# A change to a kernel

A Trainium2 kernel in raw Bass. Each change is traced through the code before it is run; then its result is given, and at the end why.

## The inputs

From the reference program:

~~~python
kernel_name = 'mk_seq_preln_d4_jaxref_r8_8ac91a'
~~~

The reference program's inputs, by name, type and shape:

~~~text
L0_attn_x: float32 [1, 2048, 128]
L0_attn_ln1_g: float32 [128]
L0_attn_ln1_b: float32 [128]
L0_attn_in_proj_w: float32 [128, 512]
L0_attn_conv_w: float32 [256, 1, 4]
L0_attn_conv_b: float32 [256]
L0_attn_x_proj_w: float32 [256, 40]
L0_attn_dt_proj_w: float32 [8, 256]
L0_attn_dt_proj_b: float32 [256]
L0_attn_A_log: float32 [256, 16]
L0_attn_D: float32 [256]
L0_attn_out_proj_w: float32 [256, 128]
L0_attn_ln2_g: float32 [128]
L0_attn_ln2_b: float32 [128]
L0_attn_ffn_w1: float32 [128, 512]
L0_attn_ffn_b1: float32 [512]
L0_attn_ffn_w2: float32 [512, 128]
L0_attn_ffn_b2: float32 [128]
L0_ffn_gate_w: float32 [128, 8]
L0_ffn_gate_b: float32 [8]
L0_ffn_w1: float32 [8, 128, 512]
L0_ffn_b1: float32 [8, 512]
L0_ffn_w2: float32 [8, 512, 128]
L0_ffn_b2: float32 [8, 128]
L1_attn_Wq: float32 [128, 128]
L1_attn_bq: float32 [128]
L1_attn_Wk: float32 [128, 128]
L1_attn_bk: float32 [128]
L1_attn_Wv: float32 [128, 128]
L1_attn_bv: float32 [128]
L1_attn_gamma: float32 [1]
L1_ffn_router_w: float32 [8, 128]
L1_ffn_w_gate: float32 [8, 128, 512]
L1_ffn_w_up: float32 [8, 128, 512]
L1_ffn_w_down: float32 [8, 512, 128]
L2_attn_Wq: float32 [128, 128]
L2_attn_bq: float32 [128]
L2_attn_Wk: float32 [128, 128]
L2_attn_bk: float32 [128]
L2_attn_Wv: float32 [128, 128]
L2_attn_bv: float32 [128]
L2_attn_Wo: float32 [128, 128]
L2_attn_bo: float32 [128]
L2_ffn_gate_w: float32 [128, 8]
L2_ffn_gate_b: float32 [8]
L2_ffn_w1: float32 [8, 128, 128]
L2_ffn_b1: float32 [8, 128]
L2_ffn_w2: float32 [8, 128, 128]
L2_ffn_b2: float32 [8, 128]
L2_ffn_w3: float32 [8, 128, 128]
L2_ffn_b3: float32 [8, 128]
L3_attn_w_qkv: float32 [128, 384]
L3_attn_w_o: float32 [128, 128]
L3_ffn_w1_w: float32 [512, 128]
L3_ffn_w1_s: float32 [512]
L3_ffn_w2_w: float32 [512, 128]
L3_ffn_w2_s: float32 [512]
L3_ffn_h1_w: float32 [512, 512]
L3_ffn_h1_s: float32 [512]
L3_ffn_h2_w: float32 [512, 512]
L3_ffn_h2_s: float32 [512]
L3_ffn_w3_w: float32 [128, 512]
L3_ffn_w3_s: float32 [128]
~~~

## The kernel

This version passes the check below. Parts that the changes do not touch are left out, as marked.

~~~python
from contextlib import ExitStack
import concourse.bass as bass
from concourse import mybir
F32 = mybir.dt.float32
BF16 = mybir.dt.bfloat16
U32 = mybir.dt.uint32
ALU = mybir.AluOpType
ACT = mybir.ActivationFunctionType
AX = mybir.AxisListType
ENGINE = mybir.EngineType
EVERY_ENGINE = [ENGINE.PE, ENGINE.Activation, ENGINE.Pool, ENGINE.DVE, ENGINE.SP]
P = 128
CT = 4
CW = CT * P
# ... lines 15 to 18 left out
class Core:
    def __init__(self, nc, ctx, t):
        self.nc, self.ctx, self.t = nc, ctx, t
        self.N = t["x"].shape[0]
        self.T = self.N // P
        self.C = self.T // CT
        self.E = t["moe0_gate_w"].shape[1]
        self.L = 0
        self.bank = [ctx.enter_context(nc.psum_tensor(f"bank{i}", [P, 512], F32)) for i in range(8)]
        self.X = self.sb("X", [P, self.T, P])
        self.xnT = self.sb("xnT", [P, self.N])
# ... lines 30 to 36 left out
        self.ident = self.sb("ident", [P, P])
# ... lines 38 to 49 left out
        self.ln_ev = self.sem("ln_ev")
        ROWS = (self.E * self.T + self.E) * P
        self.REGION, self.ROW = self.N, P + 2
        self.tri = self.sb("tri", [P, P], BF16)
        self.onesb = self.sb("onesb", [P, P], BF16)
        self.each = self.sb("each", [P, self.E])
        self.first_row = self.sb("first_row", [P, self.E])
        self.step = self.sb("step", [P, max(self.T, self.E + 2 * self.T)])
        self.token = self.sb("token", [P, 2, self.T], U32)
        self.blank = self.sb("blank", [P, 2 * self.E, self.ROW])
        self.slots = {n: nc.dram_tensor(f"{n}_slots", [ROWS, self.ROW], F32).ap() for n in ("moe0", "moe1")}
        self.answers = {n: nc.dram_tensor(f"{n}_answers", [2 * self.N + 2 * self.E * P, P], F32).ap()
                        for n in ("moe0", "moe1")}
# ... lines 63 to 66 left out
    def fill(self, sp):
        sp.wait_ge(self.made_blank, 1)
        E, REGION = self.E, self.REGION
# ... lines 70 to 75 left out
    def sb(self, name, shape, dt=F32, ctx=None):
        return (ctx or self.ctx).enter_context(self.nc.sbuf_tensor(name, shape, dt))
    def sem(self, name):
        handle = self.nc.alloc_semaphore(name=name)
        self.part_sems.append(handle)
        return handle
# ... lines 82 to 88 left out
    def norm_stats(self, h, X=None):
        v = self.nc.vector
        X = self.X if X is None else X
        tiles, done = self.sweeps[h], self.Q + h + 1
# ... lines 93 to 102 left out
    def norm_rows(self, L0, c, X=None, keep=None):
        v = self.nc.vector
        X = self.X if X is None else X
        if c < 2:
            v.wait_ge(self.ln_rs, self.Q + c + 1)
        if L0 + c >= 2 and keep is None:
            v.wait_ge(self.ln_tr, L0 + c - 1)
        for i in range(CT):
            n = c * CT + i
            dst = self.xn[:, (L0 + c) % 2, i, :] if keep is None else keep[:, n, 0:P]
            last = v.tensor_scalar(dst, X[:, n, :], self.meanvar[:, n, 0:1],
                                   self.rstd[:, n:n + 1], ALU.subtract, ALU.mult)
        last.then_inc(self.ln_xn, 1)
    def norm_vector(self, L0, X=None, keep=None):
        for h in range(len(self.sweeps)):
            self.norm_stats(h, X)
        for c in range(self.C):
            self.norm_rows(L0, c, X, keep)
    def norm_pow(self, h):
        tiles = self.sweeps[h]
# ... lines 123 to 129 left out
    def norm_tensor(self, L, bank=None, kept=None):
        pe = self.nc.tensor
        pe.wait_ge(self.ln_xn, L + 1)
        behind = 0 if bank is not None else 1
        if L > behind:
            pe.wait_ge(self.ln_ev, L - behind)
        dst = self.norm_bank(L) if bank is None else bank
        for i in range(CT):
            last = pe.transpose(dst[:, i * P:(i + 1) * P], self.xn[:, L % 2, i, :] if kept is None else kept[:, i, 0:P],
                                self.ident[:])
        last.then_inc(self.ln_tr, 1)
    def norm_bank(self, L):
        return self.bank[6 + L % 2]
    def norm_scalar(self, L, dst):
        self.nc.scalar.wait_ge(self.ln_tr, L + 1)
        self.nc.scalar.activation(dst, self.norm_bank(L)[:], ACT.Copy).then_inc(self.ln_ev, 1)
# ... lines 146 to 148 left out
def mamba(k):
    nc, t, N, C, T = k.nc, k.t, k.N, k.C, k.T
# ... lines 151 to 153 left out
    R = t["dt_proj_w"].shape[0]
    FB = t["ffn_w1"].shape[1] // P
    KC = t["conv_wT"].shape[0]
    PAD = KC - 1
    BC = 2 * NS
    assert H == 2 and BC == 32 and R <= 32
    bank = k.bank
    tmp = ExitStack()
    sb = lambda name, shape, dt=F32: k.sb(name, shape, dt, tmp)
    cols = lambda c: slice(c * CW, (c + 1) * CW)
    tiles_of = lambda c: slice(c * CT, (c + 1) * CT)
    def wait(engine, sem, count):
        if count > 0:
            engine.wait_ge(sem, count)
    with tmp:
# ... lines 169 to 217 left out
        with nc.Block() as block:
# ... lines 219 to 243 left out
            def _(pool):
# ... lines 245 to 250 left out
                g.affine_select(out=k.ident[:], in_=k.ident[:], compare_op=ALU.not_equal, fill=1.0, base=0,
                                pattern=[[-1, P]], channel_multiplier=1).then_inc(c_id, 1)
# ... lines 253 to 266 left out
                def select(part):
                    g.affine_select(out=sel[:], in_=sel[:], compare_op=ALU.not_equal, fill=1.0, base=-32 * part,
                                    pattern=[[-1, BC], [0, P]], channel_multiplier=1).then_inc(m_sel, 1)
                    pool.wait_ge(m_sel, part)
                def add_bias(c):
                    pool.wait_ge(s_xo, c + 1)
                    xt = k.X[:, tiles_of(c), :]
                    g.tensor_tensor(xt, xt, w2b[:, None, :].to_broadcast([P, CT, P]), ALU.add).then_inc(s_xb, 1)
# ... lines 275 to 279 left out
                g.memset(k.onesb[:], 1.0)
                g.memset(k.tri[:], 1.0).then_inc(c_more, 1)
                add_bias(0)
# ... lines 283 to 289 stand in the diff
                g.iota(k.blank[:, :, P].bitcast(U32), pattern=[[P, 2 * k.E]], base=2 * k.N, channel_multiplier=1)\
                    .then_inc(k.made_blank, 1)
# ... lines 292 to 393 left out
            def _(pe):
# ... lines 395 to 400 left out
                def turn(c):
                    if c == 0:
                        pe.wait_ge(c_id, 1)
                    pe.wait_ge(s_xn, c + 1)
                    wait(pe, s_tev, c)
                    for i in range(CT):
                        last = nc.tensor.transpose(bank[7][:, i * P:(i + 1) * P], k.xn[:, c % 2, i, :], k.ident[:])
                    last.then_inc(s_tr, 1)
# ... lines 409 to 418 left out
                def gate(c):
                    wait(pe, s_zev, H * c)
                    for hh in range(H):
                        nc.tensor.matmul(bank[2 + hh][:], inw[:, DI + hh * P:DI + (hh + 1) * P],
                                         xpad[:, PAD + c * CW:PAD + (c + 1) * CW], start=True, stop=True).then_inc(s_z, 1)
# ... lines 424 to 461 left out
                def take_turned(c):
                    act.wait_ge(s_tr, c + 1)
                    nc.scalar.activation(xpad[:, PAD + c * CW:PAD + (c + 1) * CW], bank[7][:], ACT.Identity, bias=b1[:],
                                         scale=g1[:]).then_inc(s_tev, 1)
# ... lines 466 to 538 left out
        hT = [dtx[:].rearrange("p h n -> p (h n)")[:, b * FB * CW:(b + 1) * FB * CW].rearrange("p (f w) -> p f w", f=FB)
              for b in range(2)]
# ... lines 541 to 543 left out
        with nc.Block() as block:
# ... lines 545 to 575 left out
                def turn(c):
                    pe.wait_ge(f_xn, c + 1)
                    if c == 0:
                        pe.wait_ge(q_dBx, U)
                    wait(pe, f_tev, c)
                    for i in range(CT):
                        last = nc.tensor.transpose(b_bank[:, i * P:(i + 1) * P], k.xn[:, c % 2, i, :], k.ident[:])
                    last.then_inc(f_tr, 1)
# ... lines 584 to 639 left out
                def take_turned(c):
                    act.wait_ge(f_tr, c + 1)
                    nc.scalar.activation(k.xnT[:, cols(c)], b_bank[:], ACT.Identity, bias=b2[:], scale=g2[:])\
                        .then_inc(f_tev, 1)
# ... lines 644 to 658 left out
            def _(dve):
# ... lines 660 to 665 left out
                def gated(c):
                    dve.wait_ge(q_yc, H * (c + 1))
                    v.tensor_tensor(yT[:], yT[:], sz[:, :, cols(c)], ALU.mult).then_inc(q_yg, 1)
                def residual(c):
                    dve.wait_ge(o_mm, c + 1)
                    xt = x1[:, tiles_of(c), :]
# ... lines 672 to 714 left out
                def add_x1(c):
                    xt = k.X[:, tiles_of(c), :]
                    v.tensor_tensor(xt, xt, x1[:, tiles_of(c), :], ALU.add).then_inc(f_x, 1)
                def add_ffn(c):
                    dve.wait_ge(f_x, c + 1)
                    dve.wait_ge(f_y, c + 1)
                    xt = k.X[:, tiles_of(c), :]
# ... lines 722 to 761 left out
def top_two(k, dve, act_sem, src, top, ti, tf, s):
    nc = k.nc
    for i in range(k.T):
        last = nc.vector.max(top[:, i, :], src[:, i, :])
    last.then_inc(s, 1)
    dve.wait_ge(s, act_sem + 1)
    for i in range(k.T):
        last = nc.vector.max_index(ti[:, i, :], top[:, i, :], src[:, i, :])
    last.then_inc(s, 1)
    dve.wait_ge(s, act_sem + 2)
    nc.vector.tensor_copy(tf[:], ti[:, :, 0:2]).then_inc(s, 1)
def experts(k, name, gated):
    nc, t, C, T, E = k.nc, k.t, k.C, k.T, k.E
    L0, bank, pre = k.L, k.bank, name
    F = t[pre + "_w1"].shape[2]
# ... lines 777 to 810 stand in the diff
        mine = sb("mine", [P, NT])
        whoi, basei = sb("whoi", [P, NT], U32), sb("basei", [P, NT], U32)
# ... lines 813 to 837 stand in the diff
                for dst, src in gates:
                    sp.dma_start(dst, src).then_inc(g_w, 16)
                for dst, src in weights:
                    sp.dma_start(dst, src).then_inc(s_w, 16)
            @block.gpsimd
# ... lines 843 to 890 stand in the diff
                        last.then_inc(s_ct, 1)
                        pe.wait_ge(s_cc, 3 + c)
                        if c >= 2:
                            pe.wait_ge(s_bx, c - 1)
                        for i in range(CT):
                            last = nc.tensor.matmul(bank[6 + c % 2][:, i * P:(i + 1) * P], combT[:, c * CT + i, :], bd[:],
# ... lines 897 to 899 left out
            def _(dve):
                v = nc.vector
                n = 0
                def step(ins):
                    nonlocal n
# ... lines 905 to 946 stand in the diff
                step(v.tensor_copy(ends[:, 0:1], tiles[:, 0:1]))
                for e in range(1, E):
                    step(v.tensor_tensor(ends[:, e:e + 1], ends[:, e - 1:e], tiles[:, e:e + 1], ALU.add))
                at = k.step[:, 0:NT]
                step(v.tensor_tensor(past[:], every(ends, NT), at[:, :, None].to_broadcast([P, NT, E]), ALU.is_le))
                step(v.tensor_tensor(used[:], past[:], every(tiles, NT), ALU.mult))
# ... lines 953 to 959 left out
                v.tensor_copy(whoi[:], mine[:])
                v.tensor_copy(basei[:], base[:]).then_inc(s_table, 1)
                if not gated:
                    m = 0
                    def also(ins):
                        nonlocal m
# ... lines 966 to 994 stand in the diff
            if i >= 0:
                engine.wait_ge(s_out[i % NY], 16 * (i // NY + 1))
        def values(engine, table, i, top_value):
            reason = "counted up to the number of tiles, and the expert is held below their number"
            return nc.values_load_multi_w_load_instructions(
                table[0:1, i:min(i + GROUP, NT)], engines=[engine], min_val=0, max_val=top_value,
                skip_runtime_bounds_check_because=reason)[1]
        with nc.Block() as block:
            @block.sync
            def _(sp):
                sp.wait_ge(s_sent, 16 * 2 * T)
                for i in range(NT):
                    if i % GROUP == 0:
                        rows_of = values(ENGINE.SP, basei, i, slots.shape[0] - P)
                    sent_out(sp, i - NB)
                    sp.dma_start(xg[:, i % NB, :], slots[bass.ds(rows_of[i % GROUP], P), :]).then_inc(s_ld[i % NB], 16)
                for i in range(NT - NY, NT):
# ... lines 1012 to 1020 stand in the diff
            def _(pool):
                for i in range(NT):
                    pool.wait_ge(s_yw, i + 1)
                    index = xg[:, i % NB, P:P + 1].bitcast(U32)
                    nc.gpsimd.indirect_dma_start(answers, bass.IndirectOffsetOnAxis(index, 0), yw[:, i % NY, :], None)\
                        .then_inc(s_out[i % NY], 16)
            @block.tensor
            def _(pe):
                experts_of = {}
                def turn_x(i):
                    loaded(pe, i)
                    wait(pe, s_xT, i)
# ... lines 1033 to 1119 stand in the diff
                        weigh(i - 1)
                def both(c):
# ... lines 1122 to 1128 stand in the diff
                for c in range(C):
                    if c + 1 < C:
                        both(c + 1)
                    onto_x(c)
def linear(k):
    nc, t, C, T = k.nc, k.t, k.C, k.T
    L0, bank = k.L, k.bank
    EPSA = 1e-6
    tmp = ExitStack()
    sb = lambda n, shape, dt=F32: k.sb("lin_" + n, shape, dt, tmp)
    sem = lambda n: k.sem("lin_" + n)
    with tmp:
        wqk, bqk, wv = sb("wqk", [P, 2 * P]), sb("bqk", [1, 2 * P]), sb("wv", [P, P])
        bv, gam = sb("bv", [P, 1]), sb("gam", [P, 1])
        rows = sb("rows", [P, T, P + 4])
# ... lines 1144 to 1151 left out
        lw, s_g, s_p, s_v, s_m, s_h = (sem(n) for n in ("w", "g", "pow", "v", "m", "half"))
        s_o, s_x, s_row = sem("o"), sem("x"), sem("row")
        s_S, s_S1, s_T, s_TQ, s_r, s_rs = (sem(n) for n in ("gram", "gram_taken", "T", "T_taken", "r", "r_steps"))
        with nc.Block() as block:
            @block.sync
            def _(sp):
                with nc.allow_non_contiguous_dma(reason="small weights"):
                    for dst, src in ((wqk[:, 0:P], t["lin_wqT"]), (wqk[:, P:2 * P], t["lin_wkT"]), (wv[:], t["lin_wv"]),
# ... lines 1160 to 1163 left out
                        sp.dma_start(dst, src).then_inc(lw, 16)
# ... lines 1165 to 1178 left out
            def _(pe):
# ... lines 1180 to 1190 left out
                for a in range(2):
                    at = slice((1 - a) * P, (2 - a) * P)
# ... lines 1193 to 1275 left out
def deep(k):
    nc, t, C, T, E = k.nc, k.t, k.C, k.T, k.E
    L0, bank = k.L, k.bank
    RING, PROBS, COMB, START = 12, 8, 11, 12
    PARTS3 = 3 * E
    IND = 32
    tmp = ExitStack()
    sb = lambda n, shape, dt=F32: k.sb("deep_" + n, shape, dt, tmp)
    sem = lambda n: k.sem("deep_" + n)
    units = E * C
    with tmp:
        gw, gb = sb("gw", [P, E]), sb("gb", [E, 1])
        w1, w2, w3 = (sb(n, [P, E, P]) for n in ("w1", "w2", "w3"))
        c1, c2, c3 = (sb(n, [P, E]) for n in ("c1", "c2", "c3"))
        lg = sb("lg", [E, k.N])
        mxs, mx, sm = sb("mxs", [E, C]), sb("mx", [E, 1]), sb("sm", [E, 1])
        pr, top, ti = sb("pr", [P, T, E]), sb("top", [P, T, E]), sb("ti", [P, T, E], U32)
        tf = sb("tf", [P, T, 2])
        pick = [sb(f"pick{j}", [P, T, E]) for j in range(2)]
# ... lines 1295 to 1299 left out
        h1, h2 = sb("h1", [P, 2, CW]), sb("h2", [P, 2, CW])
# ... lines 1301 to 1307 left out
            sem(n) for n in ("lg", "lge", "mx", "ex", "scaled", "pt", "top", "cb", "ct", "cte"))
        s_a, s_ae, s_b, s_be, s_y, s_ye, s_sp, s_pd, s_v, s_vs, s_vt, s_vte, s_o, s_x = (
            sem(n) for n in ("a", "ae", "b", "be", "y", "ye", "spread", "prod", "v", "vsteps", "vt", "vte", "o", "x"))
        mat = lambda n: t[n].rearrange("e p o -> p e o")
        col = lambda n: t[n].rearrange("e p -> p e")
        def wait(engine, sem, count):
            if count > 0:
                engine.wait_ge(sem, count)
# ... lines 1316 to 1344 left out
                def turn(c):
                    k.norm_tensor(L0 + c, bank[7])
                def gate(c):
                    if c == 0:
                        pe.wait_ge(g_w, 32)
                    wait(pe, s_lge, c)
                    nc.tensor.matmul(bank[6][0:E, :], gw[:], xT(c), start=True, stop=True).then_inc(s_lg, 1)
# ... lines 1352 to 1424 left out
                def take_turned(c):
                    act.wait_ge(k.ln_tr, L0 + c + 1)
                    nc.scalar.activation(k.xnT[:, c * CW:(c + 1) * CW], bank[7][:], ACT.Copy).then_inc(k.ln_ev, 1)
# ... lines 1428 to 1431 left out
                def exponentials():
                    act.wait_ge(s_mx, 2)
                    nc.scalar.activation(lg[:], lg[:], ACT.Exp, bias=mx[:], accum_out=sm[:]).then_inc(s_ex, 1)
# ... lines 1435 to 1490 left out
                def step(ins):
                    nonlocal n
                    n += 1
                    ins.then_inc(s_cb, 1)
                    dve.wait_ge(s_cb, n)
# ... lines 1496 to 1548 left out
def softmax_mixer(k, name, windowed):
    nc, t, C, T = k.nc, k.t, k.C, k.T
    bank = k.bank
    HEADS, HD = 16, P // 16
# ... lines 1553 to 1561 left out
    sb = lambda n, shape, dt=F32: k.sb(f"{name}_{n}", shape, dt, tmp)
    sem = lambda n: k.sem(f"{name}_{n}")
# ... lines 1564 to 1572 left out
        place = None if windowed else sb("place", [P, 2])
# ... lines 1574 to 1617 left out
        L0 = k.L
        def wait(engine, sem, count):
            if count > 0:
                engine.wait_ge(sem, count)
# ... lines 1622 to 1637 left out
            def turn(pe, y, src, n, done):
                pe.wait_ge(s_sp, 4 * y + 4)
                if y < 2:
                    pe.wait_ge(s_const, y + 1)
                    if not windowed:
                        pe.wait_ge(s_place, y + 1)
                for g in range(G):
                    last = nc.tensor.transpose(bf16_bank(n)[:, g * P:(g + 1) * P],
                                               src[y % 2][:, 2 * g:2 * g + 2].rearrange("p h s d -> p (h s d)"),
                                               k.identb[:])
                last.then_inc(done, 1)
# ... lines 1649 to 1797 left out
            def take_turned(act, c):
                act.wait_ge(k.ln_tr, L0 + c + 1)
                nc.scalar.activation(k.xnT[:, c * CW:(c + 1) * CW], bank[7][:], ACT.Copy).then_inc(k.ln_ev, 1)
# ... lines 1801 to 1976 left out
                def step(ins):
                    nonlocal n
                    n += 1
                    ins.then_inc(s_bi, 1)
                    pool.wait_ge(s_bi, n)
# ... lines 1982 to 2063 left out
def split_in_parts(k, pool, y, qk, qp, kp, left, s_sp, first=True):
    g = k.nc.gpsimd
    HEADS, HD = qk.shape[2], qk.shape[3]
    count = 5 if first else 4
    wide = lambda a, n: a[:, :, None, :].to_broadcast([P, HEADS, n, HD])
# ... lines 2069 to 2084 left out
def all_keys(k, name, b, tmp):
    nc, T, bank = k.nc, k.T, k.bank
    HEADS, HD = 16, P // 16
    G, ROWS = HEADS // 2, 6 * HD + 4
    unit = lambda n: [2 * (4 * (n // 2) + m) + n % 2 for m in range(4)]
    sb = lambda n, shape, dt=F32: k.sb(f"{name}_all_{n}", shape, dt, tmp)
    sem = lambda n: k.sem(f"{name}_all_{n}")
# ... lines 2092 to 2099 left out
    flat = lambda a: a.rearrange("p g q -> p (g q)")
# ... lines 2101 to 2104 left out
        sem(n) for n in ("bias", "xs", "qkv", "raw", "split", "kt", "qt", "ev", "ks", "s", "tile_max", "mx", "mp", "mt",
                         "q2", "kv", "t", "ex", "pv", "osb", "to_q", "rec", "on", "to_d", "onT", "proj", "x"))
# ... lines 2107 to 2140 left out
            def step(ins):
                nonlocal n
                n += 1
                ins.then_inc(s_bi, 1)
                pool.wait_ge(s_bi, n)
# ... lines 2146 to 2267 left out
def ffn3(k):
    nc, t, C = k.nc, k.t, k.C
    L0, bank = k.L, k.bank
    F = t["f3_w1"].shape[1]
    FB = F // P
    tmp = ExitStack()
    sb = lambda n, shape, dt=F32: k.sb("f3_" + n, shape, dt, tmp)
    sem = lambda n: k.sem("f3_" + n)
    with tmp:
# ... lines 2277 to 2281 left out
        sg = sb("sg", [P, 2, CW])
# ... lines 2283 to 2285 left out
        lw, s_ab, s_sg, s_a, s_m, s_g, s_y, s_ys, s_x = (
            sem(n) for n in ("w", "ab", "sg", "a", "m", "g", "y", "ys", "x"))
# ... lines 2288 to 2314 left out
        with nc.Block() as block:
# ... lines 2316 to 2368 left out
            def _(dve):
# ... lines 2370 to 2372 left out
                with dve.Fori(0, C // 2) as it:
# ... lines 2374 to 2381 left out
                    for b in range(2):
                        q = it * 2 + b
                        dve.wait_ge(s_y, q + 1)
                        v.tensor_tensor(ys[:], bank[b][:].rearrange("p (i d) -> p i d", i=CT),
                                        s3[:, None, :].to_broadcast([P, CT, P]), ALU.mult).then_inc(s_ys, 1)
                        dve.wait_ge(s_ys, q + 3)
                        xt = k.X[:, bass.ds(q * CT, CT), :]
                        v.tensor_tensor(xt, xt, ys[:], ALU.add).then_inc(s_x, 1)
                        dve.wait_ge(s_x, q + 1)
def store(k, out):
    with k.nc.Block() as block:
        @block.sync
        def _(sp):
            sp.dma_start(out.rearrange("(t p) d -> p t d", p=P), k.X[:]).then_inc(k.stored, 16)
            sp.wait_ge(k.stored, 16)
# ... lines 2397 to 2414 left out
NAMES = {
# ... lines 2416 to 2418 left out
    "conv_wT": ("L0_attn_conv_w", lambda a: a.reshape(a.shape[0], a.shape[2]).T),
    "conv_b": ("L0_attn_conv_b", None), "x_proj_w": ("L0_attn_x_proj_w", None),
    "dt_proj_w": ("L0_attn_dt_proj_w", None), "dt_proj_b": ("L0_attn_dt_proj_b", None),
    "A_log": ("L0_attn_A_log", None), "D": ("L0_attn_D", None), "out_proj_w": ("L0_attn_out_proj_w", None),
    "ln2_g": ("L0_attn_ln2_g", None), "ln2_b": ("L0_attn_ln2_b", None),
# ... lines 2424 to 2430 stand in the diff
    "lin_gamma": ("L1_attn_gamma", None),
    "moe1_gate_w": ("L1_ffn_router_w", lambda a: a.T), "moe1_w1": ("L1_ffn_w_gate", None),
# ... lines 2433 to 2447 left out
def rotary_table(np, n, half, base=10000.0):
# ... lines 2449 to 2451 left out
def kernel(**inputs):
# ... lines 2453 to 2462 left out
    shape = inputs["L0_attn_x"].shape
# ... lines 2464 to 2469 left out
~~~

## The check

Each version is built for the chip and then run in the instruction-level simulator with its race detector on. The run must end, and the outputs must be finite and agree with the reference within bounds. A version can fail by a data race, a semaphore race, a deadlock, NaN or inf, wrong values, a read of memory that it has not written, or a refusal by the build. The simulator fills memory that was never written with NaN and refuses most reads of bytes that still belong to an earlier tile. The race detector takes semaphore waits and drains, with what follows from them, as order. Queue order serves between TensorE's matmuls and transposes, except in the row-tile case below; on another engine it does not order a compute instruction's write after an earlier compute instruction's read, whatever the distance. It also counts as data races, when nothing orders them, two engines on one PSUM bank and 32-partition quadrant, reads included; two matmuls from different row tiles of one tiling mode into one bank and quadrant; and two Pool instructions in which different Q7 cores both read or both write the same 16 partitions, the cores being counted from each operand's start partition. A wait on an engine's compute instruction covers its earlier compute instructions. Most reads of SBUF or PSUM bytes last written under another tensor's name are refused, padding included.

## Change 1, to the kernel above

~~~diff
--- before.py
+++ after.py
@@ -283,7 +283,7 @@
                 g.iota(k.each[:], pattern=[[1, k.E]], base=0, channel_multiplier=0, **exact)
                 g.iota(k.first_row[:], pattern=[[k.REGION, k.E]], base=0, channel_multiplier=0, **exact)
                 g.iota(k.step[:], pattern=[[1, k.step.shape[1]]], base=0, channel_multiplier=0, **exact)
-                g.iota(k.token[:], pattern=[[k.N, 2], [P, T]], base=0, channel_multiplier=1)
+                g.iota(k.token[:], pattern=[[k.N, 2], [1, T]], base=0, channel_multiplier=T)
                 pool.wait_ge(c_more, 1)
                 g.affine_select(out=k.tri[:], in_=k.tri[:], compare_op=ALU.is_gt, fill=0.0, base=0, pattern=[[1, P]],
                                 channel_multiplier=-1)
@@ -777,34 +777,36 @@
     FB = F // P
     ROW = k.ROW
     NT = 2 * T + E - 1
-    NB, NY, GROUP = 12, 6, 13
+    NB, NY, NH, GROUP = 12, 6, 3, 13
     slots, answers = k.slots[name], k.answers[name]
     tmp = ExitStack()
     sb = lambda n, shape, dt=F32: k.sb(f"{name}_{n}", shape, dt, tmp)
     sem = lambda n: k.sem(f"{name}_{n}")
+    def wait(engine, sem, count):
+        if count > 0:
+            engine.wait_ge(sem, count)
     with tmp:
         gw = sb("gw", [P, E])
         gb = None if gated else sb("gb", [P, E])
         wa = sb("wa", [P, E, F])
         wu = sb("wu", [P, E, F]) if gated else None
         wd = sb("wd", [P, E, FB, P])
-        ba = None if gated else sb("ba", [P, E, F])
+        ba = None if gated else sb("ba", [P, E, FB])
         bd = None if gated else sb("bd", [E, P])
         comb = None if gated else sb("comb", [P, T, E])
         combT = None if gated else sb("combT", [E, T, P])
-        lg = sb("lg", [P, T, E])
-        top = sb("top", [P, T, E])
-        ti = sb("ti", [P, T, E], U32)
-        tf = sb("tf", [P, T, 2])
+        place = None if gated else [sb(f"place{j}", [P, T, E]) for j in range(2)]
+        lg, top = sb("lg", [P, T, E]), sb("top", [P, T, E])
+        ti, tf = sb("ti", [P, T, E], U32), sb("tf", [P, T, 2])
         ex, den = sb("ex", [P, T]), sb("den", [P, T])
         pick = [sb(f"pick{j}", [P, T, E]) for j in range(2)]
-        picked = sb("picked", [P, T, E])
         pickedb = sb("pickedb", [P, T, E], BF16)
-        total, totalb = sb("total", [P, E]), sb("totalb", [P, E], BF16)
+        here, before = sb("here", [P, C, E]), sb("before", [P, C + 1, E], BF16)
         rank = sb("rank", [P, T, E])
-        place = [sb(f"place{j}", [P, T, E]) for j in range(2)]
+        at_j = [sb(f"at{j}", [P, CT, E]) for j in range(2)]
         slotf = sb("slotf", [P, 2, T])
-        slot = sb("slot", [P, 2 * T], U32)
+        slot = sb("slot", [P, 2, T], U32)
+        total = sb("total", [P, E])
         over, tiles, ends = sb("over", [P, E, T]), sb("tiles", [P, E]), sb("ends", [P, E])
         past, used = sb("past", [P, NT, E]), sb("used", [P, NT, E])
         who, gone, left, base = (sb(n, [P, NT]) for n in ("who", "gone", "left", "base"))
@@ -813,25 +815,27 @@
         rows = [sb(f"rows{j}", [P, T, ROW]) for j in range(2)]
         xg = sb("xg", [P, NB, ROW])
         xgT = sb("xgT", [P, 2, P])
-        sg = sb("sg", [P, 2, F]) if gated else None
-        h = sb("h", [P, 2, F])
-        hT = sb("hT", [P, 2, FB, P])
+        wac = sb("wac", [P, 2, F])
+        wuc = sb("wuc", [P, 2, F]) if gated else None
+        h1 = sb("h1", [P, 2, F])
+        hT = sb("hT", [P, NH, FB, P])
         yw = sb("yw", [P, NY, P])
         back = sb("back", [P, C, 2, CT, P])
         g_w, g_mm, g_top, g_ex = sem("gate_w"), sem("gate_mm"), sem("gate_top"), sem("gate_ex")
-        s_w, s_v, s_rank, s_rows, s_same, s_slot, s_table, s_sent = (
-            sem(n) for n in ("weights", "routing", "rank", "rows", "same_rows", "slot", "table", "sent"))
+        s_w, s_v, s_pick, s_rank, s_id, s_share, s_same, s_slot, s_table, s_sent = (
+            sem(n) for n in ("weights", "routing", "picked", "rank", "ids", "shares", "same_rows", "slot", "table", "sent"))
+        s_den = sem("difference")
         s_ct, s_cc, s_bo, s_bx = (sem(n) for n in ("comb_turned", "comb_copied", "bias_out", "bias_added"))
         weights = [(wa[:], t[pre + "_w1"].rearrange("e p f -> p e f"))]
         if gated:
             weights.append((wu[:], t[pre + "_wu"].rearrange("e p f -> p e f")))
         else:
-            weights.append((ba[:].rearrange("p e f -> p (e f)"),
-                            t[pre + "_b1"].rearrange("e f -> (e f)").partition_broadcast(P)))
+            weights.append((ba[:], t[pre + "_b1T"]))
         weights.append((wd[:], t[pre + "_w2"].rearrange("e (f p) d -> p e f d", p=P)))
         gates = [(gw[:], t[pre + "_gate_w"])]
         if not gated:
             gates += [(gb[:], t[pre + "_gate_b"].partition_broadcast(P)), (bd[:], t[pre + "_b2"])]
+        of = lambda c: slice(c * CT, (c + 1) * CT)
         with nc.Block() as block:
             @block.sync
             def _(sp):
@@ -843,48 +847,71 @@
             def _(pool):
                 k.norm_pool()
                 pool.wait_ge(k.filled, 16 * k.FILLS)
-                pool.wait_ge(s_rows, 3)
-                pool.wait_ge(s_same, C)
-                pool.wait_ge(s_slot, 1)
-                for i in range(T):
-                    for j in range(2):
-                        index = slot[:, j * T + i:j * T + i + 1]
-                        nc.gpsimd.indirect_dma_start(slots, bass.IndirectOffsetOnAxis(index, 0), rows[j][:, i, :], None)\
-                            .then_inc(s_sent, 16)
+                pool.wait_ge(s_id, 2)
+                for c in range(C):
+                    pool.wait_ge(s_same, c + 1)
+                    pool.wait_ge(s_share, 2 * (c + 1))
+                    pool.wait_ge(s_slot, c + 1)
+                    for i in range(c * CT, (c + 1) * CT):
+                        for j in range(2):
+                            index = slot[:, j, i:i + 1]
+                            nc.gpsimd.indirect_dma_start(slots, bass.IndirectOffsetOnAxis(index, 0), rows[j][:, i, :], None)\
+                                .then_inc(s_sent, 16)
             @block.scalar
             def _(act):
+                def take_turned(c):
+                    k.norm_scalar(L0 + c, k.xnT[:, c * CW:(c + 1) * CW])
+                    nc.scalar.activation(rows[1][:, of(c), 0:P], rows[0][:, of(c), 0:P], ACT.Copy).then_inc(s_same, 1)
+                def exponentials(c):
+                    act.wait_ge(s_den, c + 1)
+                    nc.scalar.activation(ex[:, of(c)], den[:, of(c)], ACT.Exp).then_inc(g_ex, 1)
+                take_turned(0)
                 for c in range(C):
-                    k.norm_scalar(L0 + c, k.xnT[:, c * CW:(c + 1) * CW])
-                    tiles = slice(c * CT, (c + 1) * CT)
-                    nc.scalar.activation(rows[1][:, tiles, 0:P], rows[0][:, tiles, 0:P], ACT.Copy).then_inc(s_same, 1)
-                act.wait_ge(s_v, 2)
-                nc.scalar.activation(ex[:], den[:], ACT.Exp).then_inc(g_ex, 1)
+                    if c + 1 < C:
+                        take_turned(c + 1)
+                    exponentials(c)
             @block.tensor
             def _(pe):
-                turn = lambda c: k.norm_tensor(L0 + c, kept=rows[0][:, c * CT:(c + 1) * CT, :])
+                def turn(c):
+                    k.norm_tensor(L0 + c, kept=rows[0][:, of(c), :])
+                def gate(c):
+                    pe.wait_ge(k.ln_ev, L0 + c + 1)
+                    for i in range(c * CT, (c + 1) * CT):
+                        last = nc.tensor.matmul(bank[1 + c % 2][:, (i % CT) * E:(i % CT + 1) * E], k.xnT[:, i * P:(i + 1) * P],
+                                                gw[:], start=True, stop=True)
+                    last.then_inc(g_mm, 1)
+                def ranks(c):
+                    pe.wait_ge(s_pick, c + 1)
+                    dst = bank[3 + c % 2][:, 0:CT * E]
+                    flat = pickedb[:, of(c), :].rearrange("p t e -> p (t e)")
+                    nc.tensor.matmul(dst, k.tri[:], flat, start=True, stop=False)
+                    nc.tensor.matmul(dst.rearrange("p (t e) -> p t e", e=E), k.onesb[:],
+                                     before[:, c, None, :].to_broadcast([P, CT, E]), start=False, stop=False)
+                    for i in range(1, CT):
+                        last = nc.tensor.matmul(dst[:, i * E:CT * E], k.onesb[:], flat[:, 0:(CT - i) * E], start=False,
+                                                stop=(i == CT - 1))
+                    last.then_inc(s_rank, 1)
                 pe.wait_ge(g_w, 16 * len(gates))
                 turn(0)
+                turn(1)
+                gate(0)
                 for c in range(C):
+                    if c + 2 < C:
+                        turn(c + 2)
                     if c + 1 < C:
-                        turn(c + 1)
-                    pe.wait_ge(k.ln_ev, L0 + c + 1)
-                    for i in range(c * CT, (c + 1) * CT):
-                        last = nc.tensor.matmul(bank[5][:, i * E:(i + 1) * E], k.xnT[:, i * P:(i + 1) * P], gw[:],
-                                                start=True, stop=True)
-                last.then_inc(g_mm, 1)
-                pe.wait_ge(s_v, 8)
-                flat = pickedb[:].rearrange("p t e -> p (t e)")
-                nc.tensor.matmul(bank[4][:, 0:T * E], k.tri[:], flat, start=True, stop=False)
-                for i in range(1, T):
-                    last = nc.tensor.matmul(bank[4][:, i * E:T * E], k.onesb[:], flat[:, 0:(T - i) * E], start=False,
-                                            stop=(i == T - 1))
-                last.then_inc(s_rank, 1)
-                pe.wait_ge(s_v, 10)
-                nc.tensor.matmul(bank[3][:, 0:E], k.onesb[:], totalb[:], start=True, stop=True).then_inc(s_rank, 1)
+                        if c + 1 >= 2:
+                            pe.wait_ge(s_den, c)
+                        gate(c + 1)
+                    if c >= 2:
+                        pe.wait_ge(s_slot, c - 1)
+                    ranks(c)
+                nc.tensor.matmul(bank[5][:, 0:E], k.onesb[:], before[:, C, :], start=True, stop=True).then_inc(s_rank, 1)
                 if not gated:
                     pe.wait_ge(s_cc, 2)
                     for c in range(C):
                         pe.wait_ge(s_cc, 2 + c)
+                        if c < 2:
+                            pe.wait_ge(s_den, C)
                         for i in range(CT):
                             last = nc.tensor.transpose(bank[1 + c % 2][0:E, i * P:(i + 1) * P], comb[:, c * CT + i, :],
                                                        k.ident[:])
@@ -905,42 +932,66 @@
                     n += 1
                     ins.then_inc(s_v, 1)
                     dve.wait_ge(s_v, n)
-                wide = lambda a: a[:, :, None].to_broadcast([P, T, E])
+                wide = lambda a, m: a[:, :, None].to_broadcast([P, m, E])
                 every = lambda a, m: a[:, None, :].to_broadcast([P, m, E])
+                share = [rows[j][:, :, P + 1] for j in range(2)]
+                def choose(c):
+                    dve.wait_ge(g_mm, c + 1)
+                    logits = bank[1 + c % 2][:, 0:CT * E].rearrange("p (t e) -> p t e", t=CT)
+                    if gated:
+                        step(v.tensor_copy(lg[:, of(c)], logits))
+                    else:
+                        step(v.tensor_tensor(lg[:, of(c)], logits, every(gb, CT), ALU.add))
+                    for i in range(c * CT, (c + 1) * CT):
+                        last = v.max(top[:, i, :], lg[:, i, :])
+                    step(last)
+                    for i in range(c * CT, (c + 1) * CT):
+                        last = v.max_index(ti[:, i, :], top[:, i, :], lg[:, i, :])
+                    v.tensor_tensor(den[:, of(c)], top[:, of(c), 1], top[:, of(c), 0], ALU.subtract).then_inc(s_den, 1)
+                    step(last)
+                    step(v.tensor_copy(tf[:, of(c)], ti[:, of(c), 0:2]))
+                    for j in range(2):
+                        last = v.tensor_tensor(pick[j][:, of(c)], wide(tf[:, of(c), j], CT), every(k.each, CT), ALU.is_equal)
+                    step(last)
+                    step(v.tensor_tensor(pickedb[:, of(c)], pick[0][:, of(c)], pick[1][:, of(c)], ALU.add))
+                    v.nop().then_inc(s_pick, 1)
+                    step(v.tensor_reduce(here[:, c], pickedb[:, of(c)].rearrange("p t e -> p e t"), AX.X, ALU.add))
+                    step(v.tensor_tensor(before[:, c + 1], before[:, c], here[:, c], ALU.add))
+                def slots_of(c):
+                    dve.wait_ge(g_ex, c + 1)
+                    step(v.tensor_scalar(den[:, of(c)], ex[:, of(c)], 1.0, None, ALU.add))
+                    v.reciprocal(share[0][:, of(c)], den[:, of(c)]).then_inc(s_share, 1)
+                    dve.wait_ge(s_rank, c + 1)
+                    ranks = bank[3 + c % 2][:, 0:CT * E].rearrange("p (t e) -> p t e", t=CT)
+                    step(v.tensor_tensor(rank[:, of(c)], ranks, every(k.first_row, CT), ALU.add))
+                    for j in range(2):
+                        last = v.tensor_tensor(at_j[j][:], rank[:, of(c)], pick[j][:, of(c)], ALU.mult)
+                    step(last)
+                    for j in range(2):
+                        last = v.tensor_reduce(slotf[:, j, of(c)], at_j[j][:], AX.X, ALU.add)
+                    step(last)
+                    v.tensor_copy(slot[:, :, of(c)], slotf[:, :, of(c)]).then_inc(s_slot, 1)
+                    dve.wait_ge(s_share, 2 * c + 1)
+                    v.tensor_tensor(share[1][:, of(c)], ex[:, of(c)], share[0][:, of(c)], ALU.mult).then_inc(s_share, 1)
                 for j in range(2):
-                    v.tensor_copy(rows[j][:, :, P].bitcast(U32), k.token[:, j, :]).then_inc(s_rows, 1)
-                k.norm_vector(L0, keep=rows[0])
-                dve.wait_ge(g_mm, 1)
-                logits = bank[5][:, 0:T * E].rearrange("p (t e) -> p t e", t=T)
-                if gated:
-                    step(v.tensor_copy(lg[:], logits))
-                else:
+                    v.tensor_copy(rows[j][:, :, P].bitcast(U32), k.token[:, j, :]).then_inc(s_id, 1)
+                v.memset(before[:, 0], 0.0)
+                k.norm_stats(0)
+                k.norm_rows(L0, 0, keep=rows[0])
+                k.norm_stats(1)
+                if not gated:
                     dve.wait_ge(g_w, 16 * len(gates))
-                    step(v.tensor_tensor(lg[:], logits, every(gb, T), ALU.add))
-                top_two(k, dve, 0, lg, top, ti, tf, g_top)
-                step(v.tensor_tensor(den[:], top[:, :, 1], top[:, :, 0], ALU.subtract))
-                dve.wait_ge(g_top, 3)
-                for j in range(2):
-                    step(v.tensor_tensor(pick[j][:], wide(tf[:, :, j]), every(k.each, T), ALU.is_equal))
-                dve.wait_ge(g_ex, 1)
-                step(v.tensor_scalar(den[:], ex[:], 1.0, None, ALU.add))
-                share = [rows[j][:, :, P + 1] for j in range(2)]
-                step(v.reciprocal(share[0], den[:]))
-                v.tensor_tensor(share[1], ex[:], share[0], ALU.mult).then_inc(s_rows, 1)
-                step(v.tensor_tensor(picked[:], pick[0][:], pick[1][:], ALU.add))
-                step(v.tensor_copy(pickedb[:], picked[:]))
-                step(v.tensor_reduce(total[:], picked[:].rearrange("p t e -> p e t"), AX.X, ALU.add))
-                step(v.tensor_copy(totalb[:], total[:]))
-                dve.wait_ge(s_rank, 1)
-                step(v.tensor_tensor(rank[:], bank[4][:, 0:T * E].rearrange("p (t e) -> p t e", t=T),
-                                     every(k.first_row, T), ALU.add))
-                for j in range(2):
-                    step(v.tensor_tensor(place[j][:], rank[:], pick[j][:], ALU.mult))
-                    step(v.tensor_reduce(slotf[:, j, :], place[j][:], AX.X, ALU.add))
-                v.tensor_copy(slot[:], slotf[:].rearrange("p j t -> p (j t)")).then_inc(s_slot, 1)
-                dve.wait_ge(s_rank, 2)
+                choose(0)
+                k.norm_rows(L0, 1, keep=rows[0])
+                slots_of(0)
+                for c in range(1, C):
+                    if c + 1 < C:
+                        k.norm_rows(L0, c + 1, keep=rows[0])
+                    choose(c)
+                    slots_of(c)
+                dve.wait_ge(s_rank, C + 1)
                 per_tile = lambda a: a[:, :, None].to_broadcast([P, E, T])
-                step(v.tensor_copy(total[:], bank[3][:, 0:E]))
+                step(v.tensor_copy(total[:], bank[5][:, 0:E]))
                 step(v.tensor_scalar(base[:, 0:T], k.step[:, 0:T], float(P), None, ALU.mult))
                 step(v.tensor_tensor(over[:], per_tile(total), base[:, None, 0:T].to_broadcast([P, E, T]), ALU.is_gt))
                 step(v.tensor_reduce(tiles[:], over[:], AX.X, ALU.add))
@@ -966,29 +1017,26 @@
                         m += 1
                         ins.then_inc(s_cc, 1)
                         dve.wait_ge(s_cc, m)
-                    dve.wait_ge(s_rows, 3)
+                    dve.wait_ge(s_share, 2 * C)
                     for j in range(2):
-                        step(v.tensor_tensor(place[j][:], pick[j][:], wide(share[j]), ALU.mult))
+                        step(v.tensor_tensor(place[j][:], pick[j][:], wide(share[j], T), ALU.mult))
                     also(v.tensor_tensor(comb[:], place[0][:], place[1][:], ALU.add))
                     also(v.nop())
                     for c in range(C):
                         dve.wait_ge(s_ct, c + 1)
-                        also(v.tensor_copy(combT[:, c * CT:(c + 1) * CT, :],
+                        also(v.tensor_copy(combT[:, of(c), :],
                                            bank[1 + c % 2][0:E, :].rearrange("p (i q) -> p i q", i=CT)))
                         dve.wait_ge(s_bo, c + 1)
-                        xt = k.X[:, c * CT:(c + 1) * CT, :]
+                        xt = k.X[:, of(c), :]
                         v.tensor_tensor(xt, bank[6 + c % 2][:].rearrange("p (i d) -> p i d", i=CT), xt, ALU.add)\
                             .then_inc(s_bx, 1)
         k.end_norm()
         s_ld = [sem(f"load{b}") for b in range(NB)]
         s_out = [sem(f"out{b}") for b in range(NY)]
-        s_tx, s_xT, s_g, s_u, s_sg, s_hh, s_th, s_hT, s_y, s_yw = (
-            sem(n) for n in ("tx", "xT", "g", "u", "sg", "hh", "th", "hT", "y", "yw"))
+        s_tx, s_xT, s_wc, s_g, s_u, s_h1, s_hT, s_y, s_yw = (
+            sem(n) for n in ("tx", "xT", "w_copied", "g", "u", "h1", "hT", "y", "yw"))
         s_back, s_sum, s_x = [sem(f"back{c}") for c in range(C)], sem("sum"), sem("x")
         hidden_done = s_u if gated else s_g
-        def wait(engine, sem, count):
-            if count > 0:
-                engine.wait_ge(sem, count)
         def loaded(engine, i):
             engine.wait_ge(s_ld[i % NB], 16 * (i // NB + 1))
         def sent_out(engine, i):
@@ -1012,9 +1060,8 @@
                     sent_out(sp, i)
                 for c in range(C):
                     for j in range(2):
-                        a = j * k.N + c * CW
-                        sp.dma_start(back[:, c, j], answers[a:a + CW, :].rearrange("(t p) d -> p t d", p=P))\
-                            .then_inc(s_back[c], 16)
+                        mine_of = answers[j * k.N:(j + 1) * k.N, :].rearrange("(p t) d -> p t d", t=T)
+                        sp.dma_start(back[:, c, j], mine_of[:, of(c), :]).then_inc(s_back[c], 16)
                 for c in range(C):
                     sp.wait_ge(s_back[c], 16 * 2)
             @block.gpsimd
@@ -1033,87 +1080,96 @@
                     nc.tensor.transpose(bank[0][:, 0:P], xg[:, i % NB, 0:P], k.ident[:]).then_inc(s_tx, 1)
                 def hidden(i):
                     pe.wait_ge(s_xT, i + 1)
-                    wait(pe, s_sg if gated else s_hh, i - 1)
-                    one = bass.ds(experts_of[i], 1)
-                    flat = lambda w: w[:, one, :].rearrange("p o f -> p (o f)")
-                    nc.tensor.matmul(bank[1 + i % 2][:], xgT[:, i % 2, :], flat(wa), start=True, stop=True).then_inc(s_g, 1)
+                    pe.wait_ge(s_wc, i + 1)
+                    wait(pe, s_h1, i - 1)
+                    for f in range(FB):
+                        last = nc.tensor.matmul(bank[1 + i % 2][:, f * P:(f + 1) * P], wac[:, i % 2, f * P:(f + 1) * P],
+                                                xgT[:, i % 2, :], start=True, stop=True)
+                    last.then_inc(s_g, 1)
                     if gated:
-                        wait(pe, s_hh, i - 1)
-                        nc.tensor.matmul(bank[3 + i % 2][:], xgT[:, i % 2, :], flat(wu), start=True, stop=True)\
-                            .then_inc(s_u, 1)
-                def turn_h(i):
-                    pe.wait_ge(s_hh, i + 1)
-                    wait(pe, s_hT, i - 1)
-                    for f in range(FB):
-                        last = nc.tensor.transpose(bank[5 + 2 * (i % 2)][:, f * P:(f + 1) * P],
-                                                   h[:, i % 2, f * P:(f + 1) * P], k.ident[:])
-                    last.then_inc(s_th, 1)
+                        wait(pe, s_hT, i - 1)
+                        for f in range(FB):
+                            last = nc.tensor.matmul(bank[3 + i % 2][:, f * P:(f + 1) * P], wuc[:, i % 2, f * P:(f + 1) * P],
+                                                    xgT[:, i % 2, :], start=True, stop=True)
+                        last.then_inc(s_u, 1)
                 def down(i):
                     pe.wait_ge(s_hT, i + 1)
-                    wait(pe, s_yw, i)
+                    wait(pe, s_yw, i - 1)
                     one = bass.ds(experts_of[i], 1)
                     for f in range(FB):
-                        last = nc.tensor.matmul(bank[6][:, 0:P], hT[:, i % 2, f, :],
+                        last = nc.tensor.matmul(bank[6 + i % 2][:, 0:P], hT[:, i % NH, f, :],
                                                 wd[:, one, f, :].rearrange("p o d -> p (o d)"),
                                                 start=(f == 0), stop=(f == FB - 1))
                     last.then_inc(s_y, 1)
                 pe.wait_ge(s_w, 16 * len(weights))
                 for i in range(-2, NT + 1):
                     if 0 <= i + 2 < NT:
-                        if (i + 2) % GROUP == 0:
-                            experts_of.update(enumerate(values(ENGINE.PE, whoi, i + 2, E - 1), i + 2))
                         turn_x(i + 2)
                     if 0 <= i + 1 < NT:
                         hidden(i + 1)
-                    if 0 <= i < NT:
-                        turn_h(i)
                     if 0 <= i - 1:
+                        if (i - 1) % GROUP == 0:
+                            experts_of.update(enumerate(values(ENGINE.PE, whoi, i - 1, E - 1), i - 1))
                         down(i - 1)
             @block.scalar
             def _(act):
-                def gate(i):
+                def take_xT(i):
+                    act.wait_ge(s_tx, i + 1)
+                    wait(act, hidden_done, i - 1)
+                    nc.scalar.activation(xgT[:, i % 2, :], bank[0][:, 0:P], ACT.Copy).then_inc(s_xT, 1)
+                def silu(i):
                     act.wait_ge(s_g, i + 1)
-                    wait(act, s_hh, i - 1)
-                    nc.scalar.activation(sg[:, i % 2, :], bank[1 + i % 2][:], ACT.Silu).then_inc(s_sg, 1)
-                def take_hT(i):
-                    act.wait_ge(s_th, i + 1)
-                    wait(act, s_y, i - 1)
-                    nc.scalar.activation(hT[:, i % 2].rearrange("p f q -> p (f q)"), bank[5 + 2 * (i % 2)][:],
-                                         ACT.Copy if gated else ACT.Relu).then_inc(s_hT, 1)
-                for i in range(-1, NT):
-                    if gated and i + 1 < NT:
-                        gate(i + 1)
-                    if i >= 0:
-                        take_hT(i)
+                    wait(act, s_hT, i - 1)
+                    nc.scalar.activation(h1[:, i % 2, :], bank[1 + i % 2][:], ACT.Silu).then_inc(s_h1, 1)
+                def relu(i):
+                    act.wait_ge(s_h1, i + 1)
+                    wait(act, s_y, i - NH + 1)
+                    nc.scalar.activation(hT[:, i % NH].rearrange("p f q -> p (f q)"), h1[:, i % 2, :], ACT.Relu)\
+                        .then_inc(s_hT, 1)
+                for i in range(-2, NT):
+                    if 0 <= i + 2 < NT:
+                        take_xT(i + 2)
+                    if 0 <= i + 1 < NT:
+                        if gated:
+                            silu(i + 1)
+                        else:
+                            relu(i + 1)
             @block.vector
             def _(dve):
                 v = nc.vector
                 experts_of = {}
-                def take_xT(i):
-                    dve.wait_ge(s_tx, i + 1)
+                def copy_weights(i):
+                    one = bass.ds(experts_of[i], 1)
+                    flat = lambda w: w[:, one, :].rearrange("p o f -> p (o f)")
                     wait(dve, hidden_done, i - 1)
-                    v.tensor_copy(xgT[:, i % 2, :], bank[0][:, 0:P]).then_inc(s_xT, 1)
+                    if gated:
+                        v.tensor_copy(wuc[:, i % 2, :], flat(wu))
+                    v.tensor_copy(wac[:, i % 2, :], flat(wa)).then_inc(s_wc, 1)
                 def inner(i):
                     dve.wait_ge(hidden_done, i + 1)
-                    wait(dve, s_th, i - 1)
+                    tiles_of = lambda a: a.rearrange("p (f q) -> p f q", f=FB)
                     if gated:
-                        dve.wait_ge(s_sg, i + 1)
-                        v.tensor_tensor(h[:, i % 2, :], bank[3 + i % 2][:], sg[:, i % 2, :], ALU.mult).then_inc(s_hh, 1)
+                        dve.wait_ge(s_h1, i + 1)
+                        wait(dve, s_y, i - NH + 1)
+                        v.tensor_tensor(hT[:, i % NH], tiles_of(bank[3 + i % 2][:]), tiles_of(h1[:, i % 2, :]), ALU.mult)\
+                            .then_inc(s_hT, 1)
                     else:
                         bias = ba[:, bass.ds(experts_of[i], 1), :].rearrange("p o f -> p (o f)")
-                        v.tensor_tensor(h[:, i % 2, :], bank[1 + i % 2][:], bias, ALU.add).then_inc(s_hh, 1)
+                        wait(dve, s_hT, i - 1)
+                        v.tensor_tensor(tiles_of(h1[:, i % 2, :]), tiles_of(bank[1 + i % 2][:]),
+                                        bias[:, :, None].to_broadcast([P, FB, P]), ALU.add).then_inc(s_h1, 1)
                 def weigh(i):
                     loaded(dve, i)
                     dve.wait_ge(s_y, i + 1)
                     sent_out(dve, i - NY)
-                    v.tensor_scalar(yw[:, i % NY, :], bank[6][:, 0:P], xg[:, i % NB, P + 1:P + 2], None, ALU.mult)\
+                    v.tensor_scalar(yw[:, i % NY, :], bank[6 + i % 2][:, 0:P], xg[:, i % NB, P + 1:P + 2], None, ALU.mult)\
                         .then_inc(s_yw, 1)
                 dve.wait_ge(s_w, 16 * len(weights))
                 for i in range(-2, NT + 1):
                     if 0 <= i + 2 < NT:
-                        if not gated and (i + 2) % GROUP == 0:
+                        if (i + 2) % GROUP == 0:
                             experts_of.update(enumerate(values(ENGINE.DVE, whoi, i + 2, E - 1), i + 2))
-                        take_xT(i + 2)
+                        copy_weights(i + 2)
                     if 0 <= i + 1 < NT:
                         inner(i + 1)
                     if 0 <= i - 1:
@@ -1122,7 +1178,7 @@
                     dve.wait_ge(s_back[c], 16 * 2)
                     v.tensor_tensor(back[:, c, 0], back[:, c, 0], back[:, c, 1], ALU.add).then_inc(s_sum, 1)
                 def onto_x(c):
-                    xt = k.X[:, c * CT:(c + 1) * CT, :]
+                    xt = k.X[:, of(c), :]
                     dve.wait_ge(s_sum, c + 1)
                     v.tensor_tensor(xt, xt, back[:, c, 0], ALU.add).then_inc(s_x, 1)
                 both(0)
@@ -2424,7 +2480,7 @@
     "ffn_w1": ("L0_attn_ffn_w1", None), "ffn_b1": ("L0_attn_ffn_b1", None),
     "ffn_w2": ("L0_attn_ffn_w2", None), "ffn_b2": ("L0_attn_ffn_b2", None),
     "moe0_gate_w": ("L0_ffn_gate_w", None), "moe0_gate_b": ("L0_ffn_gate_b", None),
-    "moe0_w1": ("L0_ffn_w1", None), "moe0_b1": ("L0_ffn_b1", None),
+    "moe0_w1": ("L0_ffn_w1", None), "moe0_b1T": ("L0_ffn_b1", lambda a: a.reshape(a.shape[0], a.shape[1] // P, P).transpose(2, 0, 1)),
     "moe0_w2": ("L0_ffn_w2", None), "moe0_b2": ("L0_ffn_b2", None),
     "lin_wqT": ("L1_attn_Wq", lambda a: a.T), "lin_wkT": ("L1_attn_Wk", lambda a: a.T), "lin_wv": ("L1_attn_Wv", None),
     "lin_bq": ("L1_attn_bq", None), "lin_bk": ("L1_attn_bk", None), "lin_bv": ("L1_attn_bv", None),
~~~

### Trace

**Step 1. Hunks in order.**
- `k.token`: the pattern becomes `[[k.N, 2], [1, T]]` with multiplier T.
- Buffers: `ba` shrinks to `[P, E, FB]`. `here`, `before`, `at_j`, `wac`, `wuc` and `h1` are added, `hT` gets NH=3 slots, and `picked`, `totalb`, `sg` and `h` go.
- Semaphores: `s_pick`, `s_id`, `s_share`, `s_den`, `s_wc` and `s_h1` come in. `s_rows`, `s_sg`, `s_hh` and `s_th` go.
- Pool sends rows per chunk on `s_same`, `s_share` and `s_slot`.
- ACT interleaves `take_turned(c+1)` with `exponentials(c)`.
- PE gets `turn`, `gate` and `ranks` per chunk, with logits in banks 1/2, ranks in banks 3/4 and totals in bank 5.
- DVE replaces `norm_vector` and the single routing pass with `norm_stats`, `norm_rows`, `choose` and `slots_of`.
- Expert loop: the hidden layer is computed already transposed. `wac`/`wuc` are copied by DVE and `down` uses banks 6/7.
- Answers are read back as `(p t) d -> p t d`. `moe0_b1T` is a host-side reshape.

**Step 2. Token numbering and read-back.**
Token (p, t) of choice j now gets number j*N + p*T + t. The read-back takes rows j*N to (j+1)*N as `"(p t) d -> p t d", t=T`, so row p*T + t lands at partition p, tile t. The two agree, and `mine_of[:, of(c), :]` picks tiles 4c to 4c+3. The numbering closes on that rearrange.

**Step 3. Bias layout.**
`b1` of shape [E, F] becomes [E, FB, P] and is transposed to [P, E, FB]. In `inner`, partition q of block f carries hidden unit f*P + q. The matmul with stationary `wac[:, i % 2, f*P:(f+1)*P]` puts exactly those units on the output partitions. The bias broadcast over P tokens is therefore right.

**Step 4. First trips of the routing block, engine by engine.**
PE runs, after `g_w`:
1. `turn(0)`, which is `norm_tensor(L0)` with `pe.wait_ge(self.ln_xn, L + 1)`: needs ln_xn >= L0+1.
2. `turn(1)`, which is `norm_tensor(L0+1)`: needs ln_xn >= L0+2, and then ln_ev >= L0.
3. `gate(0)`, which waits for `ln_ev` L0+1 and increments `g_mm` to 1.

DVE runs:
1. two `rows[j]` copies on `s_id`, then the memset of `before[:, 0]`;
2. `k.norm_stats(0)`;
3. `k.norm_rows(L0, 0, keep=rows[0])`, which ends in `last.then_inc(self.ln_xn, 1)`: ln_xn = L0+1;
4. `k.norm_stats(1)`, and for the ungated layer the wait on `g_w`;
5. `choose(0)`, which opens with `dve.wait_ge(g_mm, c + 1)`: needs g_mm >= 1;
6. only then `k.norm_rows(L0, 1, keep=rows[0])`, which would bring ln_xn to L0+2.

Can PE reach `gate(0)` before DVE reaches item 6? PE must first pass `turn(1)`, whose wait for ln_xn >= L0+2 is met only by DVE's second `norm_rows`. DVE must first pass `choose(0)`, whose wait for g_mm is met only by `gate(0)`, issued on PE after `turn(1)`. The two form a cycle.

**Step 5. Is there any other source for those counts?**
`g_mm` is a semaphore of this layer, incremented only by `last.then_inc(g_mm, 1)` in `gate`. `gate(0)` stands after `turn(1)` in one in-order PE stream. The Trainium skill lets the tensor engine pull weight loads ahead, but says matmuls start and complete in program order, and a wait in the stream is not skipped.

`ln_xn` is incremented in `norm_rows` in the printed code. Part of `norm_stats` (lines 93 to 102) is left out, but its counts are `self.Q`-based sweeps. `norm_rows` also waits for `self.ln_rs` at `self.Q + c + 1`, a different semaphore. In the passing code `norm_vector` called all stats and then `norm_rows` for each of C chunks, and PE needed exactly one `ln_xn` count per chunk. An increment hidden in `norm_stats` would let `norm_tensor` read `rows[0]` before its chunk was written there, so the one-per-chunk count is taken.

The bound cannot be slack by one either. `L0 = k.L` is compared as L+1 for chunk L, and `norm_rows` for `L0 + c >= 2` uses the same absolute numbering. If ln_xn ran ahead by one, even `turn(0)` would not wait for its rows.

**Step 6. Do ACT or Pool break the cycle?**
ACT does `take_turned(0)` after ln_tr = L0+1, then `take_turned(1)`, which waits for ln_tr = L0+2 from `turn(1)` and stops too. Pool stops at `s_same` or `s_share`. Neither increments `ln_xn` or `g_mm`. The whole block stands still at its first chunk.

**Step 7. Later places: the total.**
After `ranks(C-1)` PE issues the bank 5 matmul on `before[:, C, :]`. The last wait of PE is `s_pick` >= C, raised by `v.nop().then_inc(s_pick, 1)`. That nop stands before `step(v.tensor_reduce(here...))` and before the write of `before[:, c + 1]`. For c = C-1 the write of `before[:, C]` is therefore ordered with nothing on PE: a data race, which only matters if the run gets that far. For `ranks(c)` itself, `before[:, c]` was written in `choose(c-1)` and waited for through `s_v`, so that read is ordered.

**Step 8. Banks and slots in brief.**
- `gate(c+1)` waits for `s_den` >= c, which covers the logits read of chunk c-1 in the same bank.
- `ranks(c)` waits for `s_slot` >= c-1, covering `slots_of(c-2)`.
- In the expert loop `hidden(i)` waits for `s_h1` >= i-1 (bank 1 + i%2), and `down(i)` waits for `s_yw` >= i-1 (bank 6 + i%2).
- The `hT` slot i%3 is guarded by `s_y` >= i-2, which covers `down(i-3)`.
- `copy_weights(i)` waits for `hidden_done` >= i-1, so `wac` slot i%2 is free.

These guards match their slot counts.

**Step 9. Weighing.**
Two faults stand. The cycle between `turn(1)` on PE and `choose(0)` on DVE holds on every schedule and is met in the first chunk of the first expert layer. The race on `before[:, C]` lies behind it and is never reached. The forecast is a run that stops with PE waiting for `ln_xn` and DVE waiting for `g_mm`.

Verdict before the run: it deadlocks (chance of passing: 3 in 100).

### Result

The version deadlocked.

~~~text
DeadlockException: Deadlock detected!
simulate(): machine quiescent with 52 timeline(s) still parked — deadlock:
  core 0 I-2721: parked on SemWait { wait: SyncWait { sync_type: semaphore, id: 120, ant_name: Some("moe0_shares"), wait_mode: sem_ge_imm, wait_value: Some(2), wait_reg: None }, receive_overhead_ns: 8 }
  core 0 I-2833: parked on SemWait { wait: SyncWait { sync_type: semaphore, id: 107, ant_name: Some("ln_tr"), wait_mode: sem_ge_imm, wait_value: Some(2), wait_reg: None }, receive_overhead_ns: 8 }
  core 0 I-2858: parked on SemWait { wait: SyncWait { sync_type: semaphore, id: 106, ant_name: Some("ln_xn"), wait_mode: sem_ge_imm, wait_value: Some(2), wait_reg: None }, receive_overhead_ns: 29 }
[cut]
~~~

## Trying a fix

Step 4 found it: PE's `ln_xn` 2 is `turn(1)` at L0 = 0, ACT's `ln_tr` 2 is `take_turned(1)`, and Pool's `moe0_shares` 2 is chunk 0; DVE's line is cut. PE must turn one chunk ahead. Step 7's `before[:, C]` race needs a wait too.

~~~diff
--- before.py
+++ after.py
@@ -894,10 +894,8 @@
                 pe.wait_ge(g_w, 16 * len(gates))
                 turn(0)
-                turn(1)
                 gate(0)
                 for c in range(C):
-                    if c + 2 < C:
-                        turn(c + 2)
                     if c + 1 < C:
+                        turn(c + 1)
                         if c + 1 >= 2:
                             pe.wait_ge(s_den, c)
@@ -906,4 +904,5 @@
                         pe.wait_ge(s_slot, c - 1)
                     ranks(c)
+                pe.wait_ge(s_slot, C)
                 nc.tensor.matmul(bank[5][:, 0:E], k.onesb[:], before[:, C, :], start=True, stop=True).then_inc(s_rank, 1)
                 if not gated:
~~~

`gate(0)` now needs only chunk 0, and every `turn(c + 1)` follows rows that DVE writes before `slots_of(c)`, so the like cycle at `turn(2)` and `ranks(0)` goes too. `s_slot` reaches C after `ranks(C - 1)` and before DVE waits for the total, so the new wait closes no cycle. The left-out parts of `norm_stats` and the untried expert loop remain the risk; the printed guards there trace clean. Chance of passing: 83 in 100.

The patched version passed the check.

The run confirms that the patched order ends with right values and no race reported (simulator only, not run on a chip). The patch cures the cycle and gives up the second chunk of lead in `turn(c + 2)`. "PE must turn one chunk ahead" is too strong: by the printed waits, moving DVE's `norm_rows` calls earlier would also do, though no run tried it. `pe.wait_ge(s_slot, C)` orders `before[:, C]`, but also holds the total behind `slots_of(C - 1)`; no run tested that hunk alone.

## Why change 1 failed

The deciding rule is that a semaphore wait in one engine's stream holds what follows it. The Trainium skill's page on hangs names unsatisfiable waits as a cause, so a chip would hang too. Before the change `norm_vector` issued every chunk's `norm_rows` before DVE's first `g_mm` wait, so no turn on PE depended on a gate; `pe.wait_ge(s_v, 10)` ordered the total.

The trace in hindsight. The forecast was right. Step 4 decided it, by writing PE's and DVE's orders side by side. Step 7's `choose(c-1)` does not fit c = 0: `before[:, 0]` is written by the memset, which DVE's later `s_v` waits cover. Step 5 rested in part on the left-out body of `norm_stats`; the printed `ln_xn` wait of 2 fits its one-per-chunk count. Step 6's "`s_same` or `s_share`" is settled as `s_share`. The trace never ran `turn(2)` against `slots_of(0)`, so it missed a second cycle, if C exceeds 2: `turn(2)` needs rows that DVE writes after `slots_of(0)`, which needs `s_rank` from `ranks(0)`, behind `turn(2)`. Step 7's race on `before[:, C]` was never met in a run: the failing version stopped before it, and the patched version has a wait against it.

To carry over. When a single pass is split into chunks interleaved over engines, list each engine's issue order for the first two or three chunks and check that no wait needs an increment that stands, on another engine or through a chain of engines, behind a wait on something later in this one.
